# A change to a kernel

A Trainium2 kernel in Tile for eight cores. Each change is traced through the code before it is run; then its result is given, and at the end why.

## The inputs

From the reference program:

~~~python
kernel_name = 'mk_audio_tower_d1_tok_audfeat512_r4_ef332b'
~~~

The reference program's inputs, by name, type and shape, before any split over the cores:

~~~text
x: bfloat16 [8, 375, 23]
L0_tok_W: bfloat16 [128, 115]
L0_tok_b: bfloat16 [128]
L0_attn_ln_g: bfloat16 [128]
L0_attn_ln_b: bfloat16 [128]
L0_attn_w_qkv: bfloat16 [128, 1536]
L0_attn_w_out: bfloat16 [512, 128]
L0_attn_b_out: bfloat16 [128]
L0_attn_w_res: bfloat16 [8, 1, 33, 1]
L0_ffn_positions: bfloat16 [128, 128]
L0_ffn_scales: bfloat16 [128]
L0_ffn_value_weight: bfloat16 [128, 128, 128]
L0_ffn_out_W: bfloat16 [128, 128]
L0_ffn_out_b: bfloat16 [128]
~~~

## The kernel

This version passes the check below.

~~~python
import ml_dtypes
import numpy as np
import concourse.bass as bass
from concourse import mybir
from concourse.kernels.custom_comms.operand import get_peer_info
from concourse.libnrt import ArmIdentity
F = mybir.dt.float32
B = mybir.dt.bfloat16
H = mybir.dt.float16
ACT = mybir.ActivationFunctionType
ALU = mybir.AluOpType
AX = mybir.AxisListType
PAD = 13
N = 384
NTOK = 2968.0
EPS = 1e-5
HALVES = (slice(0, 64), slice(64, 128))
def input_shard_spec():
    return {"x": (("core_a", "core_b", "hbm"), None, None)}
def kernel(tc, ins, outs):
    nc = tc.nc
    out = outs[0]
    GROUP = [list(range(8))]
    PA = {ArmIdentity(k, n=128).logical: ArmIdentity(k, n=128).pa for k in range(128)}
    v, s, g, pe, sp = nc.vector, nc.scalar, nc.gpsimd, nc.tensor, nc.sync
    cn = np.zeros((128, 258), np.float32)
    for t in range(3):
        for p in range(128):
            pos_ = t * 128 + p
            if pos_ >= PAD:
                cn[p, t * 64 + pos_ // 6] = 1
    cn[:, 192:256] = np.array([sum(1 for k in range(6 * m, 6 * m + 6) if k >= PAD) / 6 for m in range(64)])
    cn[0:64, 256] = 1
    cn[64:128, 257] = 1
    cdram = nc.inline_tensor(cn.astype(ml_dtypes.bfloat16), name="ctab")
    sn = np.zeros((32, 3), np.float32)
    for r in range(8):
        for k in range(2):
            sn[r * 4 + k, 0] = 1 / NTOK
            sn[r * 4 + k, 1] = -1 / NTOK
            sn[r * 4 + 2 + k, 2] = 1 / NTOK
    sdram = nc.inline_tensor(sn, name="stab")
    def mm(o, l, r, start=True, stop=True, **k):
        return pe.matmul(o, l, r, start=start, stop=stop, **k)
    def quad(o, l, r, pairs, start=True, stop=True):
        for j, p in enumerate(pairs):
            for sl in HALVES:
                mm(o[sl, j, :], l(sl, p), r(sl, p), start=start, stop=stop, skip_group_check=True)
    ENG = mybir.EngineType
    with (
        nc.allow_low_precision(reason="fp32 inside, rounded once on output"),
        tc.manual_schedule(engines={ENG.SP, ENG.PE, ENG.DVE, ENG.Activation, ENG.Pool}),
        tc.sbuf_pool(name="cst", bufs=1) as cp,
        tc.sbuf_pool(name="wk", bufs=3) as wp,
        tc.sbuf_pool(name="pk", bufs=4) as kp,
        tc.sbuf_pool(name="yk", bufs=6) as yp,
        tc.psum_pool(name="psa", bufs=3) as pa,
        tc.psum_pool(name="psb", bufs=3) as pb,
        tc.psum_pool(name="psc", bufs=1) as pc,
        tc.tile_pool(name="dr", bufs=1, space=bass.MemoryType.DRAM) as dp,
    ):
        cnt = [0]
        jk = [None]
        def T(shape, dt, name):
            return cp.tile(shape, dt, name=name)
        def ps(name, shape=(128, 512), dt=F, tag="w"):
            cnt[0] += 1
            if tag == "j":
                jk[0] = None
            pool = {"w": pa, "y": pb, "z": pc, "j": pc}[tag]
            return pool.tile(list(shape), dt, name=f"{name}_{cnt[0]}", tag=tag)
        s.preload_act_table_set("natural_log_exp_and_others")
        xw = T([128, 3, 115], B, "xw")
        xin = ins["x"]
        sp.dma_start(out=xw[PAD:128, 0, :], in_=bass.AP(xin, 0, [[23, 115], [1, 115]]))
        sp.dma_start(out=xw[:, 1:3, :], in_=bass.AP(xin, 115 * 23, [[23, 128], [128 * 23, 2], [1, 115]]))
        tokW = T([128, 115], B, "tokW")
        s.dma_start(out=tokW[:], in_=ins["L0_tok_W"][:])
        cols = T([128, 3], B, "cols")
        s.dma_start(out=cols[:, 0:1], in_=ins["L0_tok_b"][:].unsqueeze(1))
        wqkv = T([128, 1536], B, "wqkv")
        sp.dma_start(out=wqkv[:], in_=ins["L0_attn_w_qkv"][:])
        pos = T([128, 128], B, "pos")
        sp.dma_start(out=pos[:], in_=ins["L0_ffn_positions"][:])
        oW = T([128, 128], B, "oW")
        sp.dma_start(out=oW[:], in_=ins["L0_ffn_out_W"][:])
        sel2 = T([32, 3], F, "sel2")
        sp.dma_start(out=sel2[:], in_=sdram[:])
        ct = T([128, 258], B, "ct")
        sp.dma_start(out=ct[:], in_=cdram[:])
        colg = T([128, 2], B, "colg")
        sp.dma_start(out=colg[:, 0:1], in_=ins["L0_attn_ln_g"][:].unsqueeze(1))
        sp.dma_start(out=colg[:, 1:2], in_=ins["L0_attn_ln_b"][:].unsqueeze(1))
        wres = T([8, 33], B, "wres")
        sp.dma_start(out=wres[:], in_=ins["L0_attn_w_res"][:].rearrange("h a k b -> h (a k b)"))
        wsrc = T([128, 512], B, "wsrc")
        v.memset(wsrc[:], 0.0)
        onesb = T([128, 128], B, "onesb")
        g.memset(onesb[:], 1.0)
        ident = T([128, 128], B, "ident")
        g.affine_select(ident[:], onesb[:], [[-1, 128]], ALU.is_equal, 0.0, base=0, channel_multiplier=1)
        v.memset(xw[0:PAD, 0, :], 0.0)
        zer = T([128, 1], F, "zer")
        v.memset(zer[:], 0.0)
        hr = T([128, N], F, "hr")
        v.memset(hr[:, 0:PAD], 0.0)
        xnT = T([128, N], B, "xnT")
        v.memset(xnT[:, 0:PAD], 0.0)
        idf = T([128, 128], F, "idf")
        v.tensor_copy(idf[:], ident[:])
        idh = T([128, 128], H, "idh")
        v.tensor_copy(idh[:], ident[:])
        eye = T([128, 64], H, "eye")
        for sl in HALVES:
            v.tensor_copy(eye[sl, :], ident[sl, sl])
        i275 = T([128, 64], H, "i275")
        v.tensor_scalar(i275[:], eye[:], 2.75, None, ALU.mult)
        i3p = T([128, 64], H, "i3p")
        v.tensor_scalar(i3p[:], eye[:], 3.375, None, ALU.mult)
        i3n = T([128, 64], H, "i3n")
        v.tensor_scalar(i3n[:], eye[:], -3.375, None, ALU.mult)
        onesf = T([2, 128], F, "onesf")
        g.memset(onesf[:], 1.0)
        epsc = T([128, 4], F, "epsc")
        g.memset(epsc[:, 0:1], EPS)
        g.memset(epsc[:, 1:2], EPS * EPS)
        g.memset(epsc[:, 2:3], 0.1)
        g.memset(epsc[:, 3:4], 1e-12)
        mone = T([128, 1], F, "mone")
        g.memset(mone[:], -1.0)
        wz = T([8, 287], B, "wz")
        g.memset(wz[:], 0.0)
        V = T([128, 8, 16, 128], B, "V")
        gat = T([128, 2, 8, 128], B, "gat")
        gat2 = T([64, 8, 256], B, "gat2")
        blk = T([8, 8, 64], B, "blk")
        g.affine_select(
            blk[:], onesb[0:8, 0:64].unsqueeze(1).to_broadcast([8, 8, 64]), [[-1, 8], [0, 64]], ALU.is_equal, 0.0,
            base=0, channel_multiplier=1,
        )
        sel = T([128, 24, 16, 8], B, "sel")
        selv = sel[:].rearrange("p a i j -> p a (i j)")
        idx = ident[:].rearrange("p (j d) -> p d j", d=16)
        idn = ident[:].rearrange("p (i g) -> p g i", g=8)
        cen = T([128, 128], B, "cen")
        g.tensor_scalar(cen[:], ident[:], -1.0 / 128, None, ALU.add)
        for i in range(13):
            g.tensor_copy(sel[:, 0:16, i, :], idx)
        def warm(n):
            for _ in range(n):
                if jk[0] is None:
                    jk[0] = ps("junk", tag="j")
                mm(jk[0][:, 0:128], wsrc[:, 0:128], wsrc[:, 0:128], skip_group_check=True)
        warm(28)
        HF = 192
        pT = ps("pT", (128, 512), B)
        pe.transpose(pT[0:115, 0:128], xw[:, 0, :], ident[:])
        pe.transpose(pT[0:115, 384:512], tokW[:], ident[:])
        for t in (1, 2):
            pe.transpose(pT[0:115, t * 128 : (t + 1) * 128], xw[:, t, :], ident[:])
        wxT = T([115, 512], B, "wxT")
        v.tensor_copy(wxT[:], pT[0:115, :])
        colf = T([128, 1], F, "colf")
        s.copy(colf[:], cols[:, 0:1])
        pha = ps("pha", (128, HF))
        phb = ps("phb", (128, HF))
        mm(phb[:], wxT[:, 384:512], wxT[:, HF:N])
        mm(pha[:], wxT[:, 384:512], wxT[:, 0:HF])
        junk = T([128, N], F, "junk")
        stat = T([128, 4], F, "stat")
        s.activation(hr[:, HF:N], phb[:], ACT.Relu, bias=colf[:], accum_out=stat[:, 0:1])
        s.activation(junk[:, HF:N], hr[:, HF:N], ACT.Square, accum_out=stat[:, 2:3])
        v.scalar_tensor_tensor(
            hr[:, PAD:HF], pha[:, PAD:HF], colf[:], zer[:].to_broadcast([128, HF - PAD]), ALU.add, ALU.max,
            accum_out=stat[:, 1:2],
        )
        v.scalar_tensor_tensor(
            junk[:, PAD:HF], hr[:, PAD:HF], 1.0, hr[:, PAD:HF], ALU.mult, ALU.mult, accum_out=stat[:, 3:4]
        )
        wT = T([128, 8, 128], B, "wT")
        pwT = []
        for q in range(2):
            pt_ = ps("pwT", (128, 512), B, tag="y")
            pwT.append(pt_)
            for p in range(4):
                pe.transpose(pt_[:, p * 128 : (p + 1) * 128], wqkv[:, (q * 4 + p) * 128 : (q * 4 + p + 1) * 128], ident[:])
        warm(8)
        pst = ps("pst", (4, 128))
        mm(pst[:], stat[:], idf[:])
        srow = T([4, 128], F, "srow")
        v.tensor_copy(srow[:], pst[:])
        arow = T([32, 128], F, "arow")
        with tc.collective(replica_groups=GROUP, shared_outs=[arow[:]], sems=1) as cc:
            inc = cc.remote_dma_broadcast_einops(arow[:], srow[:], remote_sem=cc.sems[0], repeat="R p f -> S (R p) f")
            cc.wait_inc(cc.sems[0], inc, acquire=[arow[:]])
        s.copy(wT[:, 4:8, :].rearrange("p a b -> p (a b)"), pwT[1][:])
        v.tensor_copy(wT[:, 0:4, :].rearrange("p a b -> p (a b)"), pwT[0][:])
        warm(14)
        psm = ps("psm", (128, 3))
        mm(psm[:], arow[:], sel2[:])
        mkq = T([128, 4, 2, 128], B, "mkq")
        mqk = T([128, 4, 2, 128], B, "mqk")
        pwm = []
        for a, b in ((4, 0), (0, 4)):
            for q, sl in enumerate(HALVES):
                pw = ps("pw", (128, 4, 128), tag="y") if len(pwm) < 3 else ps("pw", (128, 4, 128), tag="z")
                for p in range(4):
                    mm(pw[:, p, :], wT[sl, a + p, :], wT[sl, b + p, :])
                pwm.append(pw)
        bn = T([128, 5], F, "bn")
        v.tensor_copy(bn[:, 3:4], psm[:, 0:1])
        v.tensor_scalar(bn[:, 0:1], psm[:, 0:1], psm[:, 1:2], EPS, ALU.mult, ALU.add)
        s.activation(bn[:, 1:2], psm[:, 2:3], ACT.Ln, bias=bn[:, 0:1])
        s.activation(bn[:, 2:3], bn[:, 1:2], ACT.Exp, scale=-0.5)
        for dst, q, pw in ((mkq, 0, pwm[0]), (mkq, 1, pwm[1]), (mqk, 1, pwm[3])):
            s.copy(dst[:, :, q, :], pw[:])
        warm(16)
        hn = T([128, N], H, "hn")
        pht = [ps("pht", (128, 128), H) for t in range(3)]
        for t in range(3):
            v.tensor_scalar(
                hn[:, t * 128 : (t + 1) * 128], hr[:, t * 128 : (t + 1) * 128], bn[:, 3:4], bn[:, 2:3],
                ALU.subtract, ALU.mult,
            )
            pe.transpose(pht[t][:], hn[:, t * 128 : (t + 1) * 128], idh[:])
        wout = T([128, 4, 128], B, "wout")
        g.tensor_copy(wout[0:1, 0, 0:1], arow[0:1, 0:1])
        gf = T([128, 3], F, "gf")
        g.tensor_copy(gf[:, 0:2], colg[:])
        g.tensor_scalar(gf[:, 2:3], gf[:, 0:1], 1.0 / 6, None, ALU.mult)
        cntb = T([128, 64], F, "cntb")
        g.tensor_scalar(cntb[:], ct[:, 192:256], gf[:, 1:2], None, ALU.mult)
        sp.dma_start(out=wout[:], in_=ins["L0_attn_w_out"][:].rearrange("(a p) c -> p a c", p=128))
        wzd = dp.tile([8, 287], B, name="wzd")
        toep = T([128, 8, 160], B, "toep")
        g.tensor_copy(wz[:, 127:160], wres[:, ::-1])
        sp.dma_start(out=wzd[:], in_=wz[:])
        wzt = wzd[:]
        rows = T([128, 3, 128], B, "rows")
        sp.dma_start(out=rows[:, 0, :], in_=ins["L0_attn_b_out"][:].partition_broadcast(128))
        sp.dma_start(out=rows[:, 1, :], in_=ins["L0_ffn_scales"][:].partition_broadcast(128))
        sp.dma_start(out=rows[:, 2, :], in_=ins["L0_ffn_out_b"][:].partition_broadcast(128))
        sp.dma_start(out=toep[:], in_=bass.AP(wzt.tensor, wzt.offset, [[1, 128], [287, 8], [1, 160]]))
        for i in range(13, 16):
            g.tensor_copy(sel[:, 0:16, i, :], idx)
        for j in range(8):
            g.tensor_copy(sel[:, 16:24, :, j], idn)
        mv = T([128, 3, 2], F, "mv")
        st6 = T([128, 3, 6], F, "st6")
        lw = T([128, 12], F, "lw")
        xn = T([128, 3, 128], B, "xn")
        def lns(t):
            v.bn_stats(st6[:, t, :], pht[t][:])
        def lna(t):
            v.bn_aggr(mv[:, t, :], st6[:, t, :])
            s.activation(lw[:, t : t + 1], mv[:, t, 1:2], ACT.Ln, bias=epsc[:, 1:2], scale=1.0 + EPS)
            s.activation(lw[:, 3 + t : 4 + t], lw[:, t : t + 1], ACT.Exp, scale=-0.5)
        def lnx(t):
            v.tensor_scalar(xn[:, t, :], pht[t][:], mv[:, t, 0:1], lw[:, 3 + t : 4 + t], ALU.subtract, ALU.mult)
        lns(0), lna(0), lns(1), lna(1), lnx(0), lns(2), lna(2), lnx(1), lnx(2)
        s.copy(mqk[:, :, 0, :], pwm[2][:])
        posT = T([128, 128], B, "posT")
        pos0 = T([128, 128], B, "pos0")
        posq = T([128, 128], B, "posq")
        posb = T([128, 128], F, "posb")
        oWT = T([128, 128], B, "oWT")
        pf_ = ps("pT3", (128, 256), B, tag="y")
        pe.transpose(pf_[:, 0:128], pos[:], ident[:])
        pe.transpose(pf_[:, 128:256], oW[:], ident[:])
        warm(34)
        pxl = ps("pxl", (128, 64), tag="z")
        for t in range(3):
            mm(pxl[:], xn[:, t, :], ct[:, t * 64 : (t + 1) * 64], start=t == 0, stop=t == 2)
        xl = T([128, 64], B, "xl")
        v.scalar_tensor_tensor(xl[:], pxl[:], gf[:, 2:3], cntb[:], ALU.mult, ALU.add)
        hs = T([128, 3, 128], F, "hs")
        for t in range(3):
            s.copy(hs[:, t, :], pht[t][:])
        s.activation(lw[:, 6:9], mv[:, :, 1], ACT.Ln, bias=epsc[:, 0:1])
        s.activation(lw[:, 9:12], lw[:, 6:9], ACT.Exp, scale=-0.5)
        s.copy(pos0[:], pf_[:, 0:128])
        s.copy(oWT[:], pf_[:, 128:256])
        hx = T([128, 3, 128], F, "hx")
        def hx_t(t):
            g.tensor_scalar(hx[:, t, :], hs[:, t, :], mv[:, t, 0:1], lw[:, 9 + t : 10 + t], ALU.subtract, ALU.mult)
        hx_t(0)
        pxT = ps("pxT", (128, N), B)
        for t in range(3):
            pe.transpose(pxT[:, t * 128 : (t + 1) * 128], xn[:, t, :], ident[:])
        gm = T([128, 512], B, "gm")
        pg = [ps("pg", (128, 256), tag="y") for q in range(2)]
        for h in range(8):
            mm(pg[h // 4][:, (h % 4) * 64 : (h % 4) * 64 + 64], mkq[:, h // 2, h % 2, :], xl[:])
        v.tensor_scalar(gm[:, 0:256], pg[0][:], 0.125, None, ALU.mult)
        s.mul(gm[:, 256:512], pg[1][:], 0.125)
        hm = T([128, 512], B, "hm")
        phm = ps("phm")
        for h in range(8):
            mm(phm[:, h * 64 : (h + 1) * 64], mqk[:, h // 2, h % 2, :], xl[:])
        s.mul(hm[:], phm[:], 0.125)
        p2 = ps("p2", (128, 4, 64), tag="z")
        gv = gm[:].rearrange("p (a q m) -> p a q m", a=4, q=2)
        for q, sl in enumerate(HALVES):
            mm(p2[sl], xl[:], gv[:, :, q, :], skip_group_check=True)
        v.tensor_scalar(xnT[:, PAD:N], pxT[:, PAD:N], gf[:, 0:1], gf[:, 1:2], ALU.mult, ALU.add)
        xnR = T([128, N], B, "xnR")
        g.tensor_copy(xnR[:].rearrange("p (a b) -> p a b", a=3), xnT[:].rearrange("p (a b) -> p a b", a=3)[:, :, ::-1])
        sm = T([128, 16], F, "sm")
        v.tensor_reduce(sm[:, 0:4], p2[:], axis=AX.X, op=ALU.max, negate=True)
        e2 = T([128, 4, 64], H, "e2")
        for p in range(4):
            s.activation(e2[:, p, :], p2[:, p, :], ACT.Exp, bias=sm[:, p : p + 1], accum_out=sm[:, 4 + p : 5 + p])
        hx_t(1)
        hx_t(2)
        g.tensor_tensor(hx[:], hx[:], hs[:], op=ALU.add)
        vt = T([128, 3, 512], B, "vt")
        m3 = T([128, 8], F, "m3")
        e3r = T([128, 4, N], B, "e3r")
        e3 = T([128, 3, 512], B, "e3")
        r3 = T([128, 4], F, "r3")
        w3 = T([128, 4, 64], B, "w3")
        U = T([128, 4, 128], H, "U")
        m1 = T([128, 3, 8], B, "m1")
        m1T = T([8, 3, 128], B, "m1T")
        e1 = T([128, 3, 512], B, "e1")
        sq1 = T([128, 3, 8, 32], F, "sq1")
        a1 = T([128, 4, N], B, "a1")
        resT = T([128, 4, N], B, "resT")
        P_ = {}
        def tl(t):
            return slice(t * 128, (t + 1) * 128)
        def pv_mm(t):
            P_["v", t] = ps("pv", tag="j" if t == 1 else "w")
            mm(P_["v", t][:], xnR[:, tl(t)], wqkv[:, 1024:1536])
        def pv_ev(t):
            s.copy(vt[:, t, :], P_["v", t][:])
        def p3_mm(p):
            P_["3", p] = ps("p3", (128, N))
            mm(P_["3", p][:], hm[:, tl(p)], xnR[:])
        def p3_mx(p):
            v.tensor_reduce(m3[:, p : p + 1], P_["3", p][:], axis=AX.X, op=ALU.max, negate=True)
        def p3_ex(p):
            s.activation(
                e3r[:, p, :], P_["3", p][:], ACT.Exp, bias=m3[:, p : p + 1], accum_out=m3[:, 4 + p : 5 + p]
            )
        def e3_T(t):
            P_["e3", t] = ps("p3t", (128, 512), B)
            for p in range(4):
                pe.transpose(P_["e3", t][:, tl(p)], e3r[:, p, tl(t)], ident[:])
        def e3_ev(t, e):
            (s.copy if e else v.tensor_copy)(e3[:, t, :], P_["e3", t][:])
        def w3_mm(ps_):
            if "w3" not in P_:
                P_["w3"] = ps("pw3", (128, 4, 64))
            for p in ps_:
                for t in range(3):
                    for q, sl in enumerate(HALVES):
                        c0 = p * 128 + q * 64
                        mm(P_["w3"][sl, p, :], vt[:, t, c0 : c0 + 64], e3[:, t, c0 : c0 + 64], start=t == 0,
                           stop=t == 2, skip_group_check=True)
        def u_mm():
            P_["u"] = ps("pu0", (128, 4, 128))
            quad(P_["u"], lambda sl, p: w3[sl, p, :], lambda sl, p: wout[sl, p, :], range(4))
        def u_ev():
            v.tensor_tensor(U[:], P_["u"][:], r3[:].unsqueeze(2).to_broadcast([128, 4, 128]), op=ALU.mult)
        def p1_mm(t):
            P_["1", t] = ps("p1")
            mm(P_["1", t][:], xnT[:, tl(t)], gm[:], stop=False, skip_group_check=True)
        def p1_mx(t):
            v.tensor_reduce(
                m1[:, t, :], P_["1", t][:].rearrange("p (a b) -> p a b", a=8), axis=AX.X, op=ALU.max, negate=True
            )
        def p1_T(ts_):
            jk[0] = None
            P_["m"] = ps("pm", (8, 256), tag="j")
            for k, t in enumerate(ts_):
                mm(P_["m"][:, k * 128 : (k + 1) * 128], m1[:, t, :], ident[:])
        def p1_Te(ts_):
            v.tensor_copy(
                m1T[:, ts_[0] : ts_[-1] + 1, :].rearrange("p a b -> p (a b)"), P_["m"][:, 0 : len(ts_) * 128]
            )
        def p1_sub(t):
            mm(P_["1", t][:], m1T[:, t, :], blk[:].rearrange("p a b -> p (a b)"), start=False, skip_group_check=True)
        def e1_ex(t):
            s.activation(e1[:, t, :], P_["1", t][:], ACT.Exp)
            e1_sum(t)
        def e1_sum(t):
            src_ = e1[:, t, :].rearrange("p (a b) -> p a b", a=8)
            w_ = 32
            while w_:
                g.tensor_tensor(sq1[:, t, :, 0:w_], src_[:, :, 0:w_], src_[:, :, w_ : 2 * w_], op=ALU.add)
                src_ = sq1[:, t]
                w_ //= 2
        def e1_rec(t):
            e1v = e1[:, t, :].rearrange("p (a b) -> p a b", a=8)
            v.reciprocal(sq1[:, t, :, 1:2], sq1[:, t, :, 0:1])
            g.tensor_tensor(e1v, e1v, sq1[:, t, :, 1:2].to_broadcast([128, 8, 64]), op=ALU.mult)
        def a1_T(t):
            P_["a", t] = ps("pa1", (128, 4, 128), B)
            for p in range(4):
                pe.transpose(P_["a", t][:, p, :], e1[:, t, tl(p)], ident[:])
        def a1_ev(t):
            v.tensor_copy(a1[:, :, tl(t)], P_["a", t][:])
        def cv_mm(p):
            pr = P_["c", p] = ps("pr", (128, N), tag="j")
            for t in range(3):
                lo_c = max(0, t * 128 - 16)
                hi_c = min(N, t * 128 + 144)
                q0 = lo_c - (t * 128 - 16)
                for q, sl in enumerate(HALVES):
                    c0 = p * 128 + q * 64
                    mm(pr[sl, lo_c:hi_c], vt[:, t, c0 : c0 + 64], toep[:, 2 * p + q, q0 : q0 + hi_c - lo_c],
                       start=t == 0, stop=t == 2, skip_group_check=True)
        def cv_ev(p):
            s.copy(resT[:, p, :], P_["c", p][:])
        def ro_mm(t):
            n = 2 if t else 1
            P_["o", t] = ps("po", (128, n, 128))
            mm(P_["o", t][:], idf[:], hx[:, t : t + n, :], stop=False, skip_group_check=True)
            for k in range(n):
                for p in range(4):
                    mm(P_["o", t][:, k, :], resT[:, p, tl(t + k)], wout[:, p, :], start=False, stop=False,
                       skip_group_check=True)
        def po_mm(t):
            n = 2 if t else 1
            for k in range(n):
                for p in range(4):
                    mm(P_["o", t][:, k, :], a1[:, p, tl(t + k)], P[:, p, :], start=False, stop=p == 3,
                       skip_group_check=True)
        def fw_q():
            P_["q"] = ps("pq", (128, 256), tag="j")
            mm(P_["q"][:, 0:128], cen[:], pos0[:])
            mm(P_["q"][:, 128:256], onesb[:], posq[:])
        def fw_qe():
            s.mul(posT[:], P_["q"][:, 0:128], -2.0)
            s.copy(posb[:], P_["q"][:, 128:256])
            g.memset(gat[:], 0.0)
            g.memset(gat2[:], 0.0)
        bg = {
            "0A": lambda: (p3_mm(0), warm(4), p3_mx(0)),
            "0G": lambda: (p1_mm(2), warm(2)),
            "0B": lambda: (e1_ex(1), p3_ex(0), p1_mx(2)),
            "1A": lambda: (p3_mm(1), p1_T((2,)), p1_Te((2,)), p3_mx(1)),
            "1G": lambda: (p3_mm(2), p1_sub(2), warm(2)),
            "1B": lambda: (e1_ex(2), p3_ex(1), e1_rec(0), p3_mx(2)),
            "2A": lambda: (p3_mm(3), warm(2), s.activation(posq[:], pos0[:], ACT.Square)),
            "2G": lambda: (cv_mm(0),),
            "2B": lambda: (p3_ex(2), cv_ev(0), e1_rec(1), p3_mx(3)),
            "3A": lambda: (cv_mm(1),),
            "3G": lambda: (a1_T(0),),
            "3B": lambda: (p3_ex(3), cv_ev(1), a1_ev(0)),
            "4A": lambda: (cv_mm(2), a1_T(1), e1_rec(2), a1_ev(1)),
            "4G": lambda: (e3_T(0), e3_T(1)),
            "4B": lambda: (e3_ev(0, 1), cv_ev(2), e3_ev(1, 0)),
            "5A": lambda: (e3_T(2), cv_mm(3), e3_ev(2, 0)),
            "5G": lambda: (w3_mm(range(4)),),
            "5B": lambda: (s.copy(w3[:], P_["w3"][:]), cv_ev(3), v.reciprocal(r3[:], m3[:, 4:8])),
            "6A": lambda: (a1_T(2), u_mm(), a1_ev(2), u_ev()),
            "6G": lambda: (fw_q(), fw_qe(), ro_mm(0)),
        }
        p1_mm(0)
        p1_mm(1)
        p1_mx(0)
        p1_mx(1)
        pv_mm(0)
        pv_mm(1)
        pv_ev(0)
        pv_ev(1)
        v.reciprocal(sm[:, 8:12], sm[:, 4:8])
        rcol = T([128, 4, 2], H, "rcol")
        v.tensor_tensor(
            rcol[:],
            ct[:, 256:258].unsqueeze(1).to_broadcast([128, 4, 2]),
            sm[:, 8:12].unsqueeze(2).to_broadcast([128, 4, 2]),
            op=ALU.mult,
        )
        pcs = ps("pcs", (2, 256), tag="z")
        for p in range(4):
            mm(pcs[:, p * 64 : (p + 1) * 64], rcol[:, p, :], e2[:, p, :])
        an = T([128, 4, 64], H, "an")
        v.tensor_tensor(an[:], e2[:], sm[:, 8:12].unsqueeze(2).to_broadcast([128, 4, 64]), op=ALU.mult)
        v.tensor_reduce(sm[0:2, 12:13], pcs[:], axis=AX.X, op=ALU.max)
        cmd = T([2, 2], F, "cmd")
        v.tensor_scalar(cmd[:], idf[0:2, 0:2], sm[0:2, 12:13], None, ALU.mult)
        cmg = T([2, 16], F, "cmg")
        with tc.collective(replica_groups=GROUP, shared_outs=[cmg[:]], sems=1) as cc:
            inc = cc.remote_dma_broadcast_einops(cmg[:], cmd[:], remote_sem=cc.sems[0], repeat="R p f -> S p (R f)")
            cc.wait_inc(cc.sems[0], inc, acquire=[cmg[:]])
        paT = ps("paT", (128, 4, 64), H, tag="y")
        for p in range(4):
            for sl in HALVES:
                pe.transpose(paT[sl, p, :], an[sl, p, :], idh[sl, sl])
        g.tensor_tensor(hx[:], hx[:], rows[:, 0:1, :].to_broadcast([128, 3, 128]), op=ALU.add)
        aT = T([128, 4, 64], H, "aT")
        s.copy(aT[:], paT[:])
        p1_T((0, 1))
        pv_mm(2)
        p1_Te((0, 1))
        PR = ((0, 1), (2, 3))
        G16 = T([128, 4, 64], H, "G16")
        pG = []
        for q in range(2):
            pg_ = ps("pG", (128, 2, 64), tag="y")
            quad(pg_, lambda sl, p: aT[sl, p, :], lambda sl, p: aT[sl, p, :], PR[q])
            pG.append(pg_)
        v.tensor_copy(G16[:, 0:2, :], pG[0][:])
        s.copy(G16[:, 2:4, :], pG[1][:])
        pv_ev(2)
        warm(2)
        p1_sub(0)
        pGG = []
        for q in range(2):
            pg_ = ps("pGG", (128, 2, 64), tag="y")
            quad(pg_, lambda sl, p: G16[sl, p, :], lambda sl, p: G16[sl, p, :], PR[q])
            pGG.append(pg_)
        g.tensor_copy(V[0:1, 0:8, 0, 0:1], cmg[0:1, 0:8].unsqueeze(2))
        vsrc = ins["L0_ffn_value_weight"]
        for a in range(8):
            sp.dma_start(
                out=V[:, a].rearrange("p d e -> p (d e)"),
                in_=bass.AP(vsrc, a * 16384, [[131072, 16], [2048, 8], [1, 2048]]),
            )
        pcm = ps("pcm", (128, 16), tag="z")
        mm(pcm[:], onesf[:], cmg[:])
        p1_sub(1)
        warm(8)
        cv = T([128, 4], F, "cv")
        v.tensor_reduce(cv[:, 0:1], pcm[:], axis=AX.X, op=ALU.max)
        v.reciprocal(cv[:, 1:2], cv[:, 0:1])
        R = []
        gt = T([128, 4, 64], F, "gt")
        v.tensor_scalar(gt[:], G16[:], cv[:, 1:2], -3.5, ALU.mult, ALU.mult)
        v.tensor_tensor(cv[:, 3:4], cv[:, 1:2], cv[:, 1:2], op=ALU.mult)
        Y = []
        for q in range(2):
            y = yp.tile([128, 2, 64], H, name="Y", tag=f"Y{q}")
            s.activation(y[:], G16[:, 2 * q : 2 * q + 2, :], ACT.Copy, scale=cv[:, 1:2])
            Y.append(y)
        for q in range(2):
            r_ = yp.tile([128, 2, 64], H, name="R", tag=f"R{q}")
            v.scalar_tensor_tensor(r_[:], pGG[q][:], cv[:, 3:4], gt[:, 2 * q : 2 * q + 2, :], ALU.mult, ALU.add)
            R.append(r_)
        Z = yp.tile([128, 4, 64], H, name="Z", tag="Z")
        s.activation(Z[:], an[:], ACT.Copy, scale=cv[:, 1:2])
        e1_ex(0)
        def zfin(R, S, Z):
            pz = ps("pzz2", (128, 4, 64), tag="z")
            for sl in HALVES:
                mm(pz[sl], i3p[sl, :], Z[sl], start=True, stop=False, skip_group_check=True)
            for sl in HALVES:
                mm(pz[sl], i275[sl, :], S[sl], start=False, stop=False, skip_group_check=True)
            quad(pz, lambda sl, p: R[p // 2][sl, p % 2, :], lambda sl, p: S[sl, p, :], range(4), start=False)
            Zn = yp.tile([128, 4, 64], H, name="Z", tag="Z")
            s.mul(Zn[:], pz[:], 0.25)
            return Zn
        S = Rp = None
        for it in range(6):
            if it:
                Rp, R, pz = R, [], []
                for q in range(2):
                    p_ = ps("pz", (128, 2, 64), tag="y")
                    quad(p_, lambda sl, p: Y[q][sl, p, :], lambda sl, p: Y[q][sl, p, :], (0, 1))
                    pz.append(p_)
                for q in range(2):
                    r_ = yp.tile([128, 2, 64], H, name="R", tag=f"R{q}")
                    v.scalar_tensor_tensor(r_[:], Y[q][:], -3.5, pz[q][:], ALU.mult, ALU.add)
                    R.append(r_)
                Z = zfin(Rp, S, Z)
            Yn, p2_ = [], []
            if it == 5:
                bg["5A"]()
            if it < 5:
                for q in range(2):
                    p_ = ps("pz2", (128, 2, 64), tag="y")
                    for sl in HALVES:
                        mm(p_[sl], i3n[sl, :], Y[q][sl], start=True, stop=False, skip_group_check=True)
                    p2_.append(p_)
                bg[f"{it}A"]()
                for q in range(2):
                    for sl in HALVES:
                        mm(p2_[q][sl], i275[sl, :], R[q][sl], start=False, stop=False, skip_group_check=True)
                    quad(p2_[q], lambda sl, p: R[q][sl, p, :], lambda sl, p: R[q][sl, p, :], (0, 1), start=False)
                    y = yp.tile([128, 2, 64], H, name="Y", tag=f"Y{q}")
                    s.mul(y[:], p2_[q][:], -0.25)
                    Yn.append(y)
            pzz = ps("pzz", (128, 4, 64), tag="z")
            quad(pzz, lambda sl, p: Y[p // 2][sl, p % 2, :], lambda sl, p: Z[sl, p, :], range(4))
            bg[f"{it}G"]()
            S = yp.tile([128, 4, 64], H, name="S", tag="S")
            v.scalar_tensor_tensor(S[:], Z[:], 3.5, pzz[:], ALU.mult, ALU.subtract)
            bg[f"{it}B"]()
            Y = Yn
        bg["6A"]()
        Z = zfin(R, S, Z)
        bg["6G"]()
        P = T([128, 4, 128], B, "P")
        for q in range(2):
            pP = ps("pP", (128, 2, 128), tag="y")
            quad(pP, lambda sl, p: Z[sl, p, :], lambda sl, p: U[sl, p, :], PR[q])
            (s.copy if q else v.tensor_copy)(P[:, 2 * q : 2 * q + 2, :], pP[:])
        h2 = T([128, 3, 128], F, "h2")
        h2b = T([128, 3, 128], F, "h2b")
        mv2 = T([128, 3, 2], F, "mv2")
        st2 = T([128, 3, 6], F, "st2")
        f2 = T([128, 3, 8], F, "f2")
        xf = T([128, 3, 128], B, "xf")
        at = T([128, 3, 128], B, "at")
        XR = T([128, 3, 16, 128], B, "XR")
        AR = T([128, 3, 8, 128], B, "AR")
        xd = [dp.tile([128, 128], B, name=f"xd{t}") for t in range(3)]
        ad = [dp.tile([128, 128], B, name=f"ad{t}") for t in range(3)]
        h2h = T([128, 3, 128], B, "h2h")
        def rep_a(t, atT, tags, evs):
            cuts = (0, 1, 5, 8) if len(tags) == 3 else (0, 4, 8)
            for q, (a, b) in enumerate(zip(cuts, cuts[1:])):
                par = ps("par", (128, b - a, 128), tag=tags[q])
                for k in range(a, b):
                    mm(par[:, k - a, :], selv[:, 16 + k, :], atT)
                evs.append((AR[:, t, a:b, :], par))
        hT = T([128, 3, 128], B, "hT")
        xfT = T([128, 3, 128], B, "xfT")
        atT = T([128, 3, 128], B, "atT")
        dd = T([128, 3, 128], F, "dd")
        def head0():
            warm(6)
            po_mm(0)
            ro_mm(1)
            po = P_["o", 0][:, 0, :]
            v.tensor_copy(h2h[:, 0, :], po)
            v.bn_stats(st2[:, 0, :], po)
            v.bn_aggr(mv2[:, 0, :], st2[:, 0, :])
            pxf = ps("pxf", (128, 128), B, tag="y")
            pe.transpose(pxf[:], h2h[:, 0, :], ident[:])
            po_mm(1)
            v.tensor_copy(hT[:, 0, :], pxf[:])
            pd = ps("pd", (128, 128), tag="z")
            mm(pd[:], hT[:, 0, :], posT[:])
            s.activation(f2[:, 0, 0:1], mv2[:, 0, 1:2], ACT.Ln, bias=epsc[:, 0:1])
            s.activation(f2[:, 0, 1:2], f2[:, 0, 0:1], ACT.Exp, scale=-0.5)
            v.tensor_scalar(f2[:, 0, 7:8], mv2[:, 0, 1:2], EPS, None, ALU.add)
            v.reciprocal(f2[:, 0, 2:3], f2[:, 0, 7:8])
            v.tensor_scalar(f2[:, 0, 3:4], f2[:, 0, 2:3], mv2[:, 0, 1:2], 128.0, ALU.mult, ALU.mult)
            b_h2()
            warm(8)
            v.scalar_tensor_tensor(dd[:, 0, :], pd[:], f2[:, 0, 1:2], posb[:], ALU.mult, ALU.add)
            v.tensor_scalar(dd[:, 0, :], dd[:, 0, :], f2[:, 0, 3:4], 1e-12, ALU.add, ALU.max)
            v.tensor_scalar(xf[:, 0, :], po, mv2[:, 0, 0:1], f2[:, 0, 1:2], ALU.subtract, ALU.mult)
            b_T()
            warm(4)
            pxf = ps("pxf", (128, 128), B, tag="y")
            pe.transpose(pxf[:], xf[:, 0, :], ident[:])
            s.activation(dd[:, 0, :], dd[:, 0, :], ACT.Ln)
            s.activation(dd[:, 0, :], dd[:, 0, :], ACT.Exp, scale=0.5)
            v.tensor_copy(xfT[:, 0, :], pxf[:])
            v.tensor_tensor(h2b[:, 0, :], po, rows[:, 2, :], op=ALU.add)
            s.activation(dd[:, 0, :], dd[:, 0, :], ACT.Ln, bias=epsc[:, 2:3])
            s.activation(dd[:, 0, :], dd[:, 0, :], ACT.Exp, scale=-1.0)
            b_bn()
            warm(5)
            pxr = []
            for q in range(4):
                pxr.append(ps("pxr", (128, 4, 128), tag="y" if q == 3 else "w"))
                for k in range(4):
                    mm(pxr[q][:, k, :], selv[:, q * 4 + k, :], xfT[:, 0, :])
            v.tensor_tensor(dd[:, 0, :], dd[:, 0, :], rows[:, 1, :], op=ALU.mult)
            v.tensor_reduce(f2[:, 0, 4:5], dd[:, 0, :], axis=AX.X, op=ALU.max, negate=True)
            b_hT()
            s.activation(at[:, 0, :], dd[:, 0, :], ACT.Exp, bias=f2[:, 0, 4:5], accum_out=f2[:, 0, 5:6])
            v.tensor_copy(XR[:, 0, 0:4, :], pxr[0][:])
            v.tensor_copy(XR[:, 0, 4:8, :], pxr[1][:])
            s.copy(XR[:, 0, 8:12, :], pxr[2][:])
            b_pd()
            warm(9)
            pat = ps("pat", (128, 128), B)
            pe.transpose(pat[:], at[:, 0, :], ident[:])
            v.tensor_copy(atT[:, 0, :], pat[:])
            s.copy(XR[:, 0, 12:16, :], pxr[3][:])
            b_xf()
            evs = []
            warm(8)
            rep_a(0, atT[:, 0, :], ("y", "w", "w"), evs)
            b_d2(1)
            v.tensor_copy(evs[0][0], evs[0][1][:])
            for o_, i_ in evs[1:]:
                s.copy(o_, i_[:])
            b_xT()
            b_xe()
        def b_h2():
            s.copy(h2[:, 1:3, :], P_["o", 1][:])
            s.copy(h2h[:, 1:3, :], P_["o", 1][:])
        def b_T():
            P_["hT"] = ps("phT", (128, 2, 128), B, tag="y")
            for k in range(2):
                pe.transpose(P_["hT"][:, k, :], h2h[:, 1 + k, :], ident[:])
        def b_bn():
            for t in (1, 2):
                v.bn_stats(st2[:, t, :], h2[:, t, :])
            for t in (1, 2):
                v.bn_aggr(mv2[:, t, :], st2[:, t, :])
            g.tensor_scalar(f2[:, 1:3, 7:8], mv2[:, 1:3, 1:2], EPS, None, ALU.add)
            g.tensor_tensor(f2[:, 1:3, 2:3], f2[:, 1:3, 7:8], mone[:].unsqueeze(1).to_broadcast([128, 2, 1]), op=ALU.pow)
            g.tensor_tensor(f2[:, 1:3, 3:4], f2[:, 1:3, 2:3], mv2[:, 1:3, 1:2], op=ALU.mult)
            g.tensor_scalar(f2[:, 1:3, 3:4], f2[:, 1:3, 3:4], 128.0, None, ALU.mult)
        def b_hT():
            s.copy(hT[:, 1:3, :], P_["hT"][:])
            s.activation(f2[:, 1:3, 0:1], mv2[:, 1:3, 1:2], ACT.Ln, bias=epsc[:, 0:1])
            s.activation(f2[:, 1:3, 1:2], f2[:, 1:3, 0:1], ACT.Exp, scale=-0.5)
            g.tensor_tensor(f2[:, 1:3, 6:7], f2[:, 1:3, 1:2], mv2[:, 1:3, 0:1], op=ALU.mult)
            g.tensor_scalar(f2[:, 1:3, 6:7], f2[:, 1:3, 6:7], -1.0, None, ALU.mult)
            g.tensor_tensor(
                h2b[:, 1:3, :], h2[:, 1:3, :], rows[:, 2:3, :].to_broadcast([128, 2, 128]), op=ALU.add
            )
        def b_pd():
            P_["pd"] = ps("pd", (128, 2, 128), tag="z")
            for k in range(2):
                mm(P_["pd"][:, k, :], hT[:, 1 + k, :], posT[:])
        def b_xf():
            for t in (1, 2):
                s.activation(xf[:, t, :], h2[:, t, :], ACT.Identity, bias=f2[:, t, 6:7], scale=f2[:, t, 1:2])
        def b_xT():
            P_["xT"] = ps("pxT", (128, 2, 128), B)
            for k in range(2):
                pe.transpose(P_["xT"][:, k, :], xf[:, 1 + k, :], ident[:])
        def b_xe():
            s.copy(xfT[:, 1:3, :], P_["xT"][:])
            for t in (1, 2):
                sp.dma_start(out=xd[t][:], in_=xfT[:, t, :])
                xdt = xd[t][:]
                sp.dma_start(
                    out=XR[:, t].rearrange("p d e -> p (d e)"),
                    in_=bass.AP(xdt.tensor, xdt.offset, [[0, 16], [2048, 8], [1, 2048]]),
                )
        def b_d2(t):
            v.scalar_tensor_tensor(dd[:, t, :], P_["pd"][:, t - 1, :], f2[:, t, 1:2], posb[:], ALU.mult, ALU.add)
        def b_ln():
            d_ = dd[:, 1:3, :]
            for t in (1, 2):
                s.activation(dd[:, t, :], dd[:, t, :], ACT.Relu, bias=f2[:, t, 3:4])
            s.activation(d_, d_, ACT.Ln, bias=epsc[:, 3:4])
            s.activation(d_, d_, ACT.Exp, scale=0.5)
            s.activation(d_, d_, ACT.Ln, bias=epsc[:, 2:3])
            s.activation(d_, d_, ACT.Exp, scale=-1.0)
        def b_mx():
            d_ = dd[:, 1:3, :]
            v.tensor_tensor(d_, d_, rows[:, 1:2, :].to_broadcast([128, 2, 128]), op=ALU.mult)
            v.tensor_reduce(f2[:, 1:3, 4:5], d_, axis=AX.X, op=ALU.max, negate=True)
            for t in (1, 2):
                s.activation(at[:, t, :], dd[:, t, :], ACT.Exp, bias=f2[:, t, 4:5], accum_out=f2[:, t, 5:6])
        def b_aT():
            P_["aT"] = ps("paT", (128, 128), B, tag="z")
            pe.transpose(P_["aT"][:], at[:, 1, :], ident[:])
            s.copy(atT[:, 1, :], P_["aT"][:])
        def b_aT2():
            s.activation(at[:, 2, :], at[:, 2, :], ACT.Copy, scale=f2[:, 2, 6:7])
            P_["aT"] = ps("paT", (128, 128), B, tag="z")
            pe.transpose(P_["aT"][:], at[:, 2, :], ident[:])
            s.copy(atT[:, 2, :], P_["aT"][:])
            sp.dma_start(out=ad[2][:], in_=atT[:, 2, :])
            adt = ad[2][:]
            sp.dma_start(
                out=AR[:, 2].rearrange("p d e -> p (d e)"),
                in_=bass.AP(adt.tensor, adt.offset, [[1024, 16], [0, 8], [1, 1024]]),
            )
        def b_py():
            P_["py2"] = ps("py2", (64, 2, 128), tag="y")
            for k in range(2):
                mm(P_["py2"][:, k, :], idf[:, k::2], h2b[:, 2, :], start=k == 0, stop=False, skip_group_check=True)
        def b_ar():
            evs = []
            rep_a(1, atT[:, 1, :], ("w", "w"), evs)
            for o_, i_ in evs:
                s.copy(o_, i_[:])
        def b_rz():
            v.reciprocal(f2[:, :, 6:7], f2[:, :, 5:6])
        C0 = (12, 0, 0)
        def prod(t, ng):
            c = C0[t]
            pr_ = kp.tile([128, 16, 128], B, name="prod", tag="prod")
            P_["pr", t, ng] = pr_
            cuts = (0, 5, 13) if t == 0 and ng == 0 else (0, 13)
            for a, b in zip(cuts, cuts[1:]):
                v.tensor_tensor(
                    pr_[:, a:b, c:], XR[:, t, a:b, c:], AR[:, t, ng : ng + 1, c:].to_broadcast([128, b - a, 128 - c]),
                    op=ALU.mult,
                )
            g.tensor_tensor(
                pr_[:, 13:16, c:], XR[:, t, 13:16, c:], AR[:, t, ng : ng + 1, c:].to_broadcast([128, 3, 128 - c]),
                op=ALU.mult,
            )
        def mats(t, ng):
            c = C0[t]
            if ng == 0:
                P_["pf", t] = ps("pf", (128, 128), tag="y")
            for dg in range(16):
                mm(P_["pf", t][:, c:], V[:, ng, dg, :], P_["pr", t, ng][:, dg, c:], start=ng == 0 and dg == 0,
                   stop=ng == 7 and dg == 15)
        def fin1(t):
            c = C0[t]
            fT = P_["fT", t] = wp.tile([128, 128], B, name="fT", tag="fT")
            if c:
                g.memset(fT[:, 0:c], 0.0)
            s.copy(fT[:, c:], P_["pf", t][:, c:])
        def fin2(t):
            if t == 2:
                for k in range(2):
                    mm(P_["py2"][:, k, :], P_["fT", t][:, k::2], oWT[:], start=False, stop=True, skip_group_check=True)
                v.tensor_copy(gat2[:, 0].rearrange("p (k c) -> p k c", k=2), P_["py2"][:])
                return
            py = ps("py", (128, 128), tag="y")
            mm(py[:], P_["fT", t][:], oWT[:])
            v.scalar_tensor_tensor(gat[:, t, 0], py[:], f2[:, t, 6:7], h2b[:, t, :], ALU.mult, ALU.add)
        OUTS = ((0, 115), (115, 243), (243, 371))
        with tc.collective(replica_groups=GROUP, shared_outs=[gat[:], gat2[:]], sems=3) as cc:
            first_send = [True]
            def send(t):
                all_ = gat[:, t] if t < 2 else gat2[:]
                for arm in tc.SwitchCoreId([mybir.EngineType.Pool], n=128):
                    r = arm.logical % 8
                    root = arm.logical - r
                    if r:
                        info = get_peer_info(arm.pa, PA[root])
                        cc.remote_dma(
                            all_[:, r],
                            all_[:, 0],
                            remote_sem=cc.sems[t],
                            pid=info.peer_pid,
                            routing_id=info.peer_routing_id,
                            dma_engine_mask=info.peer_dma_mask,
                        )
                    else:
                        if first_send[0]:
                            cc.wait_entry_barrier(synchronizes=[])
                        n_in = sum(
                            bin(get_peer_info(PA[root + q], arm.pa).peer_dma_mask).count("1") for q in range(1, 8)
                        )
                        cc.wait_inc(cc.sems[t], n_in, acquire=[all_])
                first_send[0] = False
                a, b = OUTS[t]
                if t < 2:
                    sp.dma_start(
                        out=out[:, a:b, :].rearrange("r t c -> t r c"), in_=gat[PAD if t == 0 else 0 : 128, t]
                    )
                else:
                    sp.dma_start(out=out[:, a:b, :].rearrange("r (p k) c -> p r (k c)", k=2), in_=gat2[:])
            head0()
            dv = {0: (lambda: b_d2(2), b_ln), 3: (b_mx,), 5: (b_rz,)}
            pl = {4: (b_aT,), 5: (b_ar,), 8: (b_aT2,), 21: (b_py,)}
            seq = [(t, ng) for t in range(3) for ng in range(8)]
            AHEAD = 3
            for i in range(len(seq) + AHEAD):
                if i >= AHEAD:
                    t, ng = seq[i - AHEAD]
                    mats(t, ng)
                    for f in pl.get(i - AHEAD, ()):
                        f()
                    if t and ng == 0:
                        fin1(t - 1)
                    if t and ng == 1:
                        fin2(t - 1)
                        send(t - 1)
                if i < len(seq):
                    prod(*seq[i])
                    for f in dv.get(i, ()):
                        f()
            fin1(2)
            fin2(2)
            send(2)
~~~

## The check

Each version is built for the chip and then run in the instruction-level simulator with its race detector on. The run must end, and the outputs must be finite and agree with the reference within bounds. A version can fail by a data race, a semaphore race, a deadlock, NaN or inf, wrong values, a read of memory that it has not written, or a refusal by the build. The simulator fills memory that was never written with NaN and refuses most reads of bytes that still belong to an earlier tile. Tile gives a tile its slot at its first write; tiles of one tag take their slots in the order in which the code first writes them, while other ready work may be reordered; a deadlock over slots is found when the kernel is built.

## Change 1, to the kernel above

~~~diff
--- before.py
+++ after.py
@@ -151,7 +151,7 @@
                 if jk[0] is None:
                     jk[0] = ps("junk", tag="j")
                 mm(jk[0][:, 0:128], wsrc[:, 0:128], wsrc[:, 0:128], skip_group_check=True)
-        warm(28)
+        warm(25)
         HF = 192
         pT = ps("pT", (128, 512), B)
         pe.transpose(pT[0:115, 0:128], xw[:, 0, :], ident[:])
@@ -214,7 +214,7 @@
         s.activation(bn[:, 2:3], bn[:, 1:2], ACT.Exp, scale=-0.5)
         for dst, q, pw in ((mkq, 0, pwm[0]), (mkq, 1, pwm[1]), (mqk, 1, pwm[3])):
             s.copy(dst[:, :, q, :], pw[:])
-        warm(16)
+        warm(12)
         hn = T([128, N], H, "hn")
         pht = [ps("pht", (128, 128), H) for t in range(3)]
         for t in range(3):
@@ -257,7 +257,7 @@
             s.activation(lw[:, 3 + t : 4 + t], lw[:, t : t + 1], ACT.Exp, scale=-0.5)
         def lnx(t):
             v.tensor_scalar(xn[:, t, :], pht[t][:], mv[:, t, 0:1], lw[:, 3 + t : 4 + t], ALU.subtract, ALU.mult)
-        lns(0), lna(0), lns(1), lna(1), lnx(0), lns(2), lna(2), lnx(1), lnx(2)
+        lns(0), lna(0), lns(1), lna(1), lns(2), lna(2), lnx(0), lnx(1), lnx(2)
         s.copy(mqk[:, :, 0, :], pwm[2][:])
         posT = T([128, 128], B, "posT")
         pos0 = T([128, 128], B, "pos0")
@@ -298,6 +298,7 @@
         for h in range(8):
             mm(phm[:, h * 64 : (h + 1) * 64], mqk[:, h // 2, h % 2, :], xl[:])
         s.mul(hm[:], phm[:], 0.125)
+        s.activation(posq[:], pos0[:], ACT.Square)
         p2 = ps("p2", (128, 4, 64), tag="z")
         gv = gm[:].rearrange("p (a q m) -> p a q m", a=4, q=2)
         for q, sl in enumerate(HALVES):
@@ -437,26 +438,27 @@
             g.memset(gat[:], 0.0)
             g.memset(gat2[:], 0.0)
         bg = {
-            "0A": lambda: (p3_mm(0), warm(4), p3_mx(0)),
-            "0G": lambda: (p1_mm(2), warm(2)),
-            "0B": lambda: (e1_ex(1), p3_ex(0), p1_mx(2)),
-            "1A": lambda: (p3_mm(1), p1_T((2,)), p1_Te((2,)), p3_mx(1)),
-            "1G": lambda: (p3_mm(2), p1_sub(2), warm(2)),
-            "1B": lambda: (e1_ex(2), p3_ex(1), e1_rec(0), p3_mx(2)),
-            "2A": lambda: (p3_mm(3), warm(2), s.activation(posq[:], pos0[:], ACT.Square)),
-            "2G": lambda: (cv_mm(0),),
-            "2B": lambda: (p3_ex(2), cv_ev(0), e1_rec(1), p3_mx(3)),
-            "3A": lambda: (cv_mm(1),),
-            "3G": lambda: (a1_T(0),),
-            "3B": lambda: (p3_ex(3), cv_ev(1), a1_ev(0)),
-            "4A": lambda: (cv_mm(2), a1_T(1), e1_rec(2), a1_ev(1)),
-            "4G": lambda: (e3_T(0), e3_T(1)),
-            "4B": lambda: (e3_ev(0, 1), cv_ev(2), e3_ev(1, 0)),
-            "5A": lambda: (e3_T(2), cv_mm(3), e3_ev(2, 0)),
-            "5G": lambda: (w3_mm(range(4)),),
-            "5B": lambda: (s.copy(w3[:], P_["w3"][:]), cv_ev(3), v.reciprocal(r3[:], m3[:, 4:8])),
-            "6A": lambda: (a1_T(2), u_mm(), a1_ev(2), u_ev()),
+            "0A": lambda: (p3_mm(1), p3_mx(0), p3_mx(1), warm(2)),
+            "0G": lambda: (warm(2),),
+            "0B": lambda: (p3_ex(0), cv_ev(0)),
+            "1A": lambda: (p3_mm(2), p3_mx(2)),
+            "1G": lambda: (p3_mm(3),),
+            "1B": lambda: (p3_ex(1), p3_ex(2)),
+            "2A": lambda: (p1_mm(2), p3_mx(3)),
+            "2G": lambda: (cv_mm(1),),
+            "2B": lambda: (p3_ex(3), cv_ev(1), e1_rec(0)),
+            "3A": lambda: (e3_T(0), p1_mx(2)),
+            "3G": lambda: (e3_T(1),),
+            "3B": lambda: (e3_ev(0, 1), e3_ev(1, 1), e1_rec(1)),
+            "4A": lambda: (p1_T((2,)), e3_T(2), p1_Te((2,)), e3_ev(2, 0)),
+            "4G": lambda: (p1_sub(2), w3_mm(range(4))),
+            "4B": lambda: (s.copy(w3[:], P_["w3"][:]), e1_ex(2), v.reciprocal(r3[:], m3[:, 4:8])),
+            "5A": lambda: (cv_mm(2), u_mm(), u_ev()),
+            "5G": lambda: (a1_T(0),),
+            "5B": lambda: (cv_ev(2), a1_ev(0)),
+            "6A": lambda: (a1_T(1), cv_mm(3), cv_ev(3), a1_ev(1)),
             "6G": lambda: (fw_q(), fw_qe(), ro_mm(0)),
+            "7": lambda: (e1_rec(2), a1_T(2), a1_ev(2)),
         }
         p1_mm(0)
         p1_mm(1)
@@ -506,8 +508,8 @@
         v.tensor_copy(G16[:, 0:2, :], pG[0][:])
         s.copy(G16[:, 2:4, :], pG[1][:])
         pv_ev(2)
-        warm(2)
         p1_sub(0)
+        e1_ex(0)
         pGG = []
         for q in range(2):
             pg_ = ps("pGG", (128, 2, 64), tag="y")
@@ -523,7 +525,9 @@
         pcm = ps("pcm", (128, 16), tag="z")
         mm(pcm[:], onesf[:], cmg[:])
         p1_sub(1)
-        warm(8)
+        p3_mm(0)
+        cv_mm(0)
+        warm(2)
         cv = T([128, 4], F, "cv")
         v.tensor_reduce(cv[:, 0:1], pcm[:], axis=AX.X, op=ALU.max)
         v.reciprocal(cv[:, 1:2], cv[:, 0:1])
@@ -542,7 +546,7 @@
             R.append(r_)
         Z = yp.tile([128, 4, 64], H, name="Z", tag="Z")
         s.activation(Z[:], an[:], ACT.Copy, scale=cv[:, 1:2])
-        e1_ex(0)
+        e1_ex(1)
         def zfin(R, S, Z):
             pz = ps("pzz2", (128, 4, 64), tag="z")
             for sl in HALVES:
@@ -598,6 +602,7 @@
             pP = ps("pP", (128, 2, 128), tag="y")
             quad(pP, lambda sl, p: Z[sl, p, :], lambda sl, p: U[sl, p, :], PR[q])
             (s.copy if q else v.tensor_copy)(P[:, 2 * q : 2 * q + 2, :], pP[:])
+        bg["7"]()
         h2 = T([128, 3, 128], F, "h2")
         h2b = T([128, 3, 128], F, "h2b")
         mv2 = T([128, 3, 2], F, "mv2")
~~~

### Trace

1. The diff, hunk by hunk.
 - `warm(28)` becomes `warm(25)` and `warm(16)` becomes `warm(12)`: fewer matmuls into the "j" junk tile.
 - The `lns/lna/lnx` line moves `lnx(0)` after `lna(2)`: `st6`, `mv`, `lw`, `xn`, `pht`.
 - `s.activation(posq[:], pos0[:], ACT.Square)` moves from "2A" to just after the `hm` scaling.
 - The `bg` table is rewritten: tags "w" (3 slots) and "j" (1 slot), tiles p1, p3, pm, p3t, pw3, pu0, pa1, pr; new key "7".
 - `warm(2)` before `p1_sub(0)` goes; `e1_ex(0)` comes right after `p1_sub(0)`.
 - After `p1_sub(1)`: `p3_mm(0)`, `cv_mm(0)`, `warm(2)` replace `warm(8)`.
 - The former `e1_ex(0)` place holds `e1_ex(1)`; `bg["7"]()` runs after `P`.

2. Warm counts. These matmuls only write junk nobody reads, so fewer change no value. Closed.

3. Does any `lnx(t)` now miss its statistics? `lnx(0)` reads `mv[:,0]` and `lw[:,3]`, both made by `lna(0)`, earlier in the line. Each column is distinct per t. Closed by the indices.

4. Is `pos0` written before the moved Square? `s.copy(pos0[:], pf_[:, 0:128])` stands earlier, also on ACT, and Tile tracks the read after write. `posq` is allocated beside `posT` and first read in `fw_q`, at "6G". Closed.

5. Tag "w", three slots. Entering the section, `p1_0`, `p1_1` and `pv0` are live; `pv_ev(0)` frees the third, and `pv2` takes it while `p1_0` and `p1_1` stay live. The base code does the same there, so slots come from a free pool rather than by strict rotation.
 - `p3_mm(0)`: `p1_0` was last read by `e1_ex(0)`, earlier on ACT, and `pv2` by `pv_ev(2)`. A slot is free.
 - "0A" `p3_mm(1)`: `p3_0` and `p1_1` are live at most, one slot remains.
 - "1A" `p3_mm(2)`: `e1_ex(1)` and `p3_ex(0)` are earlier. "1G" `p3_mm(3)`: p3_1, p3_2, p3_3 make three.
 - "2A" `p1_mm(2)` follows `p3_ex(1)` and `p3_ex(2)` of "1B".
 - "3A" and "3G": `p1_2`, p3t0, p3t1 make three, `p3_3` having gone in "2B". "4A" `e3_T(2)` follows both evictions of "3B". "4G" pw3: `p1_2`, p3t2, pw3.
 - "5A" pu0, "5G" pa1_0, "6A" pa1_1 and "6G" po0 each find earlier tiles evicted, and "7" pa1_2 finds a slot with only po0 live.
 "w" closes.

6. Data order in the new table. `e1_rec(0)` at "2B" follows `e1_sum(0)`; `e1_rec(1)` at "3B" precedes `a1_T(1)` at "6A"; `e1_rec(2)` precedes `a1_T(2)` in "7". `p1_mx(2)` at "3A" precedes `p1_T((2,))` at "4A", and `p1_sub(2)` at "4G" precedes `e1_ex(2)` at "4B". `w3` is copied in "4B" before `u_mm` in "5A". All of `resT` is written by `cv_ev(3)` in "6A" before `ro_mm(0)`. `po_mm(0)` needs `a1` block 0, from "5B". Closed.

7. Tag "j", one slot. `cv_mm(0)` runs `ps("pr", (128, N), tag="j")`, which also sets `jk[0] = None`. The next line is `warm(2)`. Its test `if jk[0] is None` is true, so `ps("junk", tag="j")` makes a new tile in `pc`, which has `bufs=1`. Its first matmul needs the slot that pr_0 holds. When is pr_0 released? After its last accessor, `cv_ev(0)`: `s.copy(resT[:, p, :], P_["c", p][:])`, now in "0B".

8. Can ACT reach `cv_ev(0)` while PE stands at that junk matmul? ACT order from there: the two `s.activation(y[:], ...)`, `Z`, `e1_ex(1)`, then in iteration 0 `s.mul(y[:], p2_[q][:], -0.25)` for q = 0 and 1, then "0B" with `p3_ex(0)` and `cv_ev(0)`. The early ones need only `pcm` and `p1_sub(1)`, before the warm on PE, so they finish. The two `s.mul` need the `pz2` matmuls (`mm(p_[sl], i3n...)`, `i275`, and the `quad`), which PE issues after the warm.

9. The cycle: the PE junk matmul waits for `cv_ev(0)`; `cv_ev(0)` sits on ACT behind `s.mul(y)`; `s.mul(y)` waits for `pz2` matmuls; those sit on PE behind the junk matmul. `tc.manual_schedule` names PE and Activation, so both streams are taken in written order. Its body is not printed; if it let ready work pass, `cv_ev(0)` could go early and break the cycle. The Trainium skill's page on the PSUM buffer calls the ScalarE queue strict FIFO, and its TensorE page lets only LDWEIGHTS be pulled ahead of matmuls, so the chip cannot undo it either.

10. Did the base hold this pattern? There `cv_mm(0)` is "2G" after the warm of "2A", `cv_ev(0)` is "2B", and no `warm` lies between any `cv_mm` and its `cv_ev`. The new code has three in between: this one, "0A" and "0G". The latter two reuse `jk[0]` from the first and add no new wait.

11. Other "j" uses: pr_1 is evicted in "2B" before pm in "4A"; pm by `p1_Te` before pr_2 in "5A"; pr_2 in "5B" before pr_3; pr_3 in "6A" before pq. No other junk tile falls between a write and its read. Closed.

12. Weighing. Values, "w" slots and read order close. The single-slot "j" tag closes a wait cycle between PE and ACT in iteration 0, which should be found when slots are assigned at build. The only doubt is whether the scheduler may move `cv_ev(0)` forward. The forecast is a deadlock.

Verdict before the run: it deadlocks (chance of passing: 5 in 100).

### Result

The version deadlocked.

~~~text
concourse.bass_interp.DeadlockException: Deadlock detected!
Tile junk_38_609 (needed by I-610, InstMatmult from kernel.py::44) is waiting for a slot of tag 'j' of pool 'psc' (bufs=1); all of that tag's slots are held by pr_37_602.
If the tiles on a line above must be live at the same time, raise bufs= for their tag or give some of them another tag.
Core 0, ins I-611, InstMatmult from kernel.py::44 deadlocked waiting for instruction I-610, InstMatmult from kernel.py::44 to start in instruction I-611
Core 0, ins I-636, InstMatmult from kernel.py::44 deadlocked waiting for instruction I-611, InstMatmult from kernel.py::44 to start in instruction I-636
Core 0, ins I-644, InstTensorReduce from kernel.py::342 deadlocked waiting for instruction I-642, InstMatmult from kernel.py::44 to complete in instruction I-644
Core 0, ins I-645, InstMatmult from kernel.py::44 deadlocked waiting for instruction I-642, InstMatmult from kernels/tile_own_72635083bd5
~~~

## Trying a fix

Steps 7 to 9 found this: `junk_38_609`, needed by I-610, waits for the only `j` slot, held by `pr_37_602`. A repair must put `cv_mm(0)` after every warm preceding `cv_ev(0)`; the end of "0G" does so and keeps the eviction in "0B". The message is cut.

~~~diff
--- before.py
+++ after.py
@@ -440,5 +440,5 @@
         bg = {
             "0A": lambda: (p3_mm(1), p3_mx(0), p3_mx(1), warm(2)),
-            "0G": lambda: (warm(2),),
+            "0G": lambda: (warm(2), cv_mm(0)),
             "0B": lambda: (p3_ex(0), cv_ev(0)),
             "1A": lambda: (p3_mm(2), p3_mx(2)),
@@ -527,5 +527,4 @@
         p1_sub(1)
         p3_mm(0)
-        cv_mm(0)
         warm(2)
         cv = T([128, 4], F, "cv")
~~~

All three warms now share one junk tile whose only accessors are earlier PE matmuls, so `pr_0` gets the slot after them. Its eviction in "0B" waits for nothing behind it on PE, and `cv_mm(1)` in "2G" comes later. The "w" tiles stay within three slots, and `resT` still has every block before `ro_mm(0)`. A second fault in the rewritten table, hidden by the deadlock, is the remaining risk, and a small one. Chance of passing: 90 in 100.

The patched version passed the check.

The run confirms that the fault is cured for the check; the patched version was not run on a chip. It gives up the early place of `cv_mm(0)`, before iteration 0. "A repair must put `cv_mm(0)` after every warm" is false: `cv_ev(0)` written directly after `cv_mm(0)`, ahead of the warm, would likely serve too, untested.

## Why change 1 failed

The rule is one live tile for tag "j": `pc` has `bufs=1`, by the code and the message, and tiles of one tag are first written in code order, as the check states. The instruction that frees the slot must then not depend, directly or through its engine's order, on work that the request for the slot holds up. Here the `pz2` matmuls stand on PE behind the junk matmul that makes the request. The first kernel was protected because no `warm` stood between any `cv_mm` and its `cv_ev`.

On a chip. The build stops while the instructions are being ordered, so no program exists and nothing reaches a chip.

The trace in hindsight. Step 9 decided it, with the slot from step 7 and the ACT order from step 8.

Step 8 is false in "need only `pcm` and `p1_sub(1)`": the `y` activations also read `G16` and `Z` reads `an`. Both come from lines before the warm, so the finding stands.

Step 9 left one doubt on unprinted scheduler code, whether `cv_ev(0)` might go early; the deadlock settles that it did not.

To carry over. When a matmul is moved ahead of its evacuation and its PSUM tag has one slot, check every helper in between that may request that tag, here `warm` after `ps` has reset `jk[0]`. Then follow whether the evacuating engine's earlier work needs matmuls written behind that request.
